# A change to a kernel

A Trainium2 kernel in Tile. Each change is traced through the code before it is run; then its result is given, and at the end why.

## The inputs

From the reference program:

~~~python
kernel_name = 'mk_prb_d1_jaxref_r4_38b7f1'
~~~

The reference program's inputs, by name, type and shape:

~~~text
L0_attn_x: float32 [2, 2048, 256]
L0_attn_time_decay: float32 [256]
L0_attn_time_first: float32 [256]
L0_attn_key_w: float32 [256, 256]
L0_attn_value_w: float32 [256, 256]
L0_attn_recep_w: float32 [256, 256]
L0_attn_out_w: float32 [256, 256]
L0_ffn_gate_w: float32 [8, 256]
L0_ffn_gate_b: float32 [8]
L0_ffn_w1: float32 [8, 256, 256]
L0_ffn_b1: float32 [8, 256]
L0_ffn_w3: float32 [8, 256, 256]
L0_ffn_b3: float32 [8, 256]
L0_ffn_w2: float32 [8, 256, 256]
L0_ffn_b2: float32 [8, 256]
L0_ffn_ws1: float32 [512, 256]
L0_ffn_bs1: float32 [512]
L0_ffn_ws3: float32 [512, 256]
L0_ffn_bs3: float32 [512]
L0_ffn_ws2: float32 [256, 512]
L0_ffn_bs2: float32 [256]
~~~

## The kernel

This version passes the check below.

~~~python
from contextlib import ExitStack
import concourse.bass as bass
import concourse.tile as tile
from concourse import mybir
from concourse.bass import ts
from concourse.masks import make_identity
from concourse._compat import with_exitstack
F32 = mybir.dt.float32
AF = mybir.ActivationFunctionType
ALU = mybir.AluOpType
AX = mybir.AxisListType
PSUM = bass.MemoryType.PSUM
P = 128
B, T, C = 2, 2048, 256
E = 8
I = 256
SI = 512
W = 512
NSTEP = T // W
NC = C // P
NT = W // P
NI = I // P
NSI = SI // P
EPS = 1e-5
V_B1, V_B3, V_BS1, V_BS3, V_TD, V_TF = 0, E * NI, 2 * E * NI, 2 * E * NI + NSI, 2 * E * NI + 2 * NSI, 2 * E * NI + 2 * NSI + NC
NV = V_TF + NC
@with_exitstack
def rwkv_moe_kernel(
    ctx: ExitStack,
    tc: tile.TileContext,
    x: bass.AP,
    vecs: bass.AP,
    w_gate: bass.AP,
    b_gate: bass.AP,
    w_attn: bass.AP,
    w_exp: bass.AP,
    b_out: bass.AP,
    w_sh13: bass.AP,
    w_sh2: bass.AP,
    out: bass.AP,
):
    nc = tc.nc
    const = ctx.enter_context(tc.tile_pool(name="const", bufs=1))
    two = ctx.enter_context(tc.tile_pool(name="two", bufs=2))
    four = ctx.enter_context(tc.tile_pool(name="four", bufs=4))
    one = ctx.enter_context(tc.tile_pool(name="one", bufs=1))
    ps_h = ctx.enter_context(tc.tile_pool(name="ps_h", bufs=4, space=PSUM))
    ps_o = ctx.enter_context(tc.tile_pool(name="ps_o", bufs=2, space=PSUM))
    ps_p = ctx.enter_context(tc.tile_pool(name="ps_p", bufs=2, space=PSUM))
    def fixed(shape, name):
        return const.tile(shape, F32, tag=name, name=name)
    def load_x(s):
        tiles = []
        for b in range(B):
            xt = four.tile([P, NT, C], F32, tag="x", name=f"x_{s}_{b}")
            nc.sync.dma_start(xt, x[b, ts(s, W), :].rearrange("(n p) c -> p n c", p=P))
            tiles.append(xt)
        return tiles
    xs = {0: load_x(0)}
    vec = fixed([P, NV], "vec")
    nc.sync.dma_start(vec, vecs)
    wg = fixed([P, NC, E], "wg")
    nc.sync.dma_start(wg, w_gate.rearrange("p (k e) -> p k e", k=NC))
    bg = fixed([P, E], "bg")
    nc.sync.dma_start(bg, b_gate.partition_broadcast(P))
    wa = {}
    for n, name in enumerate(("wv", "wr", "wo")):
        wa[name] = fixed([P, NC, C], name)
        nc.sync.dma_start(wa[name], w_attn[n].rearrange("p (k d) -> p k d", k=NC))
    we = []
    for e in range(E):
        t = fixed([P, 3, NC, C], f"we{e}")
        nc.sync.dma_start(t, w_exp[e].rearrange("p (m k d) -> p m k d", m=3, k=NC))
        we.append(t)
    ws13 = fixed([P, 2, NC, SI], "ws13")
    nc.sync.dma_start(ws13, w_sh13.rearrange("p (m k i) -> p m k i", m=2, k=NC))
    ws2 = fixed([P, NSI, C], "ws2")
    nc.sync.dma_start(ws2, w_sh2.rearrange("p (k d) -> p k d", k=NSI))
    bo = fixed([P, C], "bo")
    nc.gpsimd.memset(bo, 0.0)
    nc.sync.dma_start(bo[: E + 1, :], b_out)
    ident = fixed([P, P], "ident")
    make_identity(nc, ident)
    zero = fixed([P, 1], "zero")
    nc.gpsimd.memset(zero, 0.0)
    eps = fixed([P, 1], "eps")
    nc.gpsimd.memset(eps, EPS)
    rev = fixed([P, E], "rev")
    for e in range(E):
        nc.gpsimd.memset(rev[:, e : e + 1], float(E - e))
    pad = fixed([P, B * NT, P], "pad")
    nc.gpsimd.memset(pad, 0.0)
    nc.gpsimd.memset(pad[:, :, E : E + 1], 1.0)
    tdp = fixed([P, NC], "tdp")
    nc.vector.tensor_scalar(tdp, vec[:, V_TD : V_TD + NC], 0.0, None, ALU.max)
    st_pp = fixed([P, NC], "st_pp")
    nc.gpsimd.memset(st_pp, -10000.0)
    st_bb = fixed([P, NC], "st_bb")
    nc.gpsimd.memset(st_bb, 0.0)
    st_aa = fixed([P, B, NC], "st_aa")
    nc.gpsimd.memset(st_aa, 0.0)
    xnT, rw, gate, gateT = {}, {}, {}, {}
    def norm(s):
        stats = two.tile([P, B * NT, 6], F32, tag="stats", name=f"stats_{s}")
        mv = two.tile([P, B * NT, 2], F32, tag="mv", name=f"mv_{s}")
        for b in range(B):
            for n in range(NT):
                nc.vector.bn_stats(stats[:, b * NT + n, :], xs[s][b][:, n, :])
                nc.vector.bn_aggr(mv[:, b * NT + n, :], stats[:, b * NT + n, :])
        rstd = two.tile([P, B * NT], F32, tag="rstd", name=f"rstd_{s}")
        nc.scalar.activation(rstd, mv[:, :, 1], AF.Sqrt, bias=eps)
        nc.vector.reciprocal(rstd, rstd)
        for b in range(B):
            yield
            xT = four.tile([P, NC, W], F32, tag="xnT", name=f"xnT_{s}_{b}")
            xnT[s, b] = xT
            tp = [ps_p.tile([P, W], F32, tag="p", name=f"tp_{s}_{b}_{k}") for k in range(NC)]
            for n in range(NT):
                i = b * NT + n
                xn = four.tile([P, C], F32, tag="xn", name=f"xn_{s}_{i}")
                nc.vector.tensor_scalar(
                    xn, xs[s][b][:, n, :], mv[:, i, 0:1], rstd[:, i : i + 1], ALU.subtract, ALU.mult
                )
                for k in range(NC):
                    nc.tensor.transpose(tp[k][:, ts(n, P)], xn[:, ts(k, P)], ident)
            for k in range(NC):
                nc.scalar.copy(xT[:, k, :], tp[k])
    def router(s):
        G = B * NT
        lp = ps_p.tile([P, G, E], F32, tag="p", name=f"lp_{s}")
        for b in range(B):
            for n in range(NT):
                for k in range(NC):
                    nc.tensor.matmul(
                        lp[:, b * NT + n, :], xnT[s, b][:, k, ts(n, P)], wg[:, k, :],
                        start=(k == 0), stop=(k == NC - 1),
                    )
        def small(name, cols=E):
            return two.tile([P, G, cols] if cols > 1 else [P, G], F32, tag=name, name=f"{name}_{s}")
        def over_e(a):
            return a.unsqueeze(2).to_broadcast([P, G, E])
        revb = rev.unsqueeze(1).to_broadcast([P, G, E])
        sc, eq, first, second, rest = (small(n) for n in ("sc", "eq", "first", "second", "rest"))
        m, q = small("m", 1), small("q", 1)
        nc.vector.tensor_tensor(sc, lp, bg.unsqueeze(1).to_broadcast([P, G, E]), ALU.add)
        nc.vector.tensor_reduce(m, sc, AX.X, ALU.max)
        nc.vector.tensor_tensor(sc, sc, over_e(m), ALU.subtract)
        nc.scalar.activation(sc, sc, AF.Exp)
        nc.vector.tensor_reduce(q, sc, AX.X, ALU.add)
        nc.vector.reciprocal(q, q)
        nc.vector.tensor_tensor(sc, sc, over_e(q), ALU.mult)
        def best(of, which):
            nc.vector.tensor_reduce(m, of, AX.X, ALU.max)
            nc.vector.tensor_tensor(eq, of, over_e(m), ALU.is_equal)
            nc.vector.tensor_tensor(eq, eq, revb, ALU.mult)
            nc.vector.tensor_reduce(q, eq, AX.X, ALU.max)
            nc.vector.tensor_tensor(which, revb, over_e(q), ALU.is_equal)
        best(sc, first)
        nc.vector.scalar_tensor_tensor(rest, first, -2.0, sc, ALU.mult, ALU.add)
        best(rest, second)
        g = small("gate")
        nc.vector.tensor_tensor(first, first, second, ALU.add)
        nc.vector.tensor_tensor(g, first, sc, ALU.mult)
        gate[s] = g
        nc.vector.tensor_copy(pad[:, :, :E], g)
        yield
        for b in range(B):
            gp = ps_p.tile([P, W], F32, tag="p", name=f"gp_{s}_{b}")
            for n in range(NT):
                nc.tensor.transpose(gp[:, ts(n, P)], pad[:, b * NT + n, :], ident)
            gT = four.tile([P, W], F32, tag="gT", name=f"gT_{s}_{b}")
            nc.scalar.copy(gT, gp)
            gateT[s, b] = gT
    def decay(s, c):
        td, tf = vec[:, V_TD + c : V_TD + c + 1], vec[:, V_TF + c : V_TF + c + 1]
        def wide(name, pool=two, cols=W):
            return pool.tile([P, cols], F32, tag=name, name=f"{name}_{s}_{c}")
        pp = wide("pp", one, W + 1)
        nc.gpsimd.tensor_copy(pp[:, 0:1], st_pp[:, c : c + 1])
        nc.vector.tensor_tensor_scan(
            pp[:, 1:], tdp[:, c : c + 1].to_broadcast([P, W]), zero.to_broadcast([P, W]),
            pp[:, 0:1], ALU.add, ALU.add,
        )
        nc.gpsimd.tensor_copy(st_pp[:, c : c + 1], pp[:, W:])
        was, now = pp[:, :W], pp[:, 1:]
        e1, e2, e1b, e2b = wide("e1"), wide("e2"), wide("e1b"), wide("e2b")
        nc.gpsimd.tensor_tensor(e1b, was, now, ALU.subtract)
        nc.scalar.activation(e1b, e1b, AF.Exp)
        nc.vector.scalar_tensor_tensor(e2b, was, td, now, ALU.add, ALU.subtract)
        nc.scalar.activation(e2b, e2b, AF.Exp)
        d = wide("d", one)
        nc.vector.scalar_tensor_tensor(d, was, tf, was, ALU.add, ALU.subtract)
        nc.gpsimd.tensor_scalar(e1, d, 0.0, None, ALU.max)
        nc.scalar.activation(e1, e1, AF.Exp, scale=-1.0)
        nc.gpsimd.tensor_scalar(e2, d, 0.0, None, ALU.min)
        nc.scalar.activation(e2, e2, AF.Exp)
        bb = wide("bb", one, W + 1)
        nc.gpsimd.tensor_copy(bb[:, 0:1], st_bb[:, c : c + 1])
        nc.vector.tensor_tensor_scan(bb[:, 1:], e1b, e2b, bb[:, 0:1], ALU.mult, ALU.add)
        nc.gpsimd.tensor_copy(st_bb[:, c : c + 1], bb[:, W:])
        den = wide("den", one)
        nc.gpsimd.tensor_tensor(den, e1, bb[:, :W], ALU.mult)
        nc.vector.tensor_tensor(den, den, e2, ALU.add)
        nc.vector.tensor_scalar(den, den, 1e-6, None, ALU.add)
        nc.vector.reciprocal(den, den)
        nc.vector.scalar_tensor_tensor(e1, e1, 0.5, den, ALU.mult, ALU.mult)
        nc.vector.scalar_tensor_tensor(e2, e2, 0.5, den, ALU.mult, ALU.mult)
        return e1, e2, e1b, e2b
    def attention(s):
        for b in range(B):
            rw[s, b] = four.tile([P, NC, W], F32, tag="rw", name=f"rw_{s}_{b}")
        for c in range(NC):
            of_state, of_v, e1b, e2b = decay(s, c)
            for b in range(B):
                yield
                def wide(name, pool=two, cols=W):
                    return pool.tile([P, cols], F32, tag=name, name=f"{name}_{s}_{b}_{c}")
                vr = []
                for name in ("wv", "wr"):
                    pt = ps_p.tile([P, W], F32, tag="p", name=f"{name}p_{s}_{b}_{c}")
                    for k in range(NC):
                        nc.tensor.matmul(
                            pt, wa[name][:, k, ts(c, P)], xnT[s, b][:, k, :],
                            start=(k == 0), stop=(k == NC - 1),
                        )
                    vr.append(pt)
                v, r = vr
                u = wide("u", one)
                nc.vector.tensor_tensor(u, e2b, v, ALU.mult)
                wkv = wide("wkv")
                nc.vector.tensor_tensor(wkv, of_v, v, ALU.mult)
                th = wide("th")
                nc.scalar.activation(th, r, AF.Tanh, scale=0.5)
                aa = wide("aa", two, W + 1)
                state = st_aa[:, b, c : c + 1]
                nc.gpsimd.tensor_copy(aa[:, 0:1], state)
                nc.vector.tensor_tensor_scan(aa[:, 1:], e1b, u, aa[:, 0:1], ALU.mult, ALU.add)
                nc.gpsimd.tensor_copy(state, aa[:, W:])
                nc.gpsimd.tensor_tensor(aa[:, :W], aa[:, :W], of_state, ALU.mult)
                nc.gpsimd.tensor_tensor(wkv, wkv, aa[:, :W], ALU.add)
                nc.vector.scalar_tensor_tensor(rw[s, b][:, c, :], th, 1.0, wkv, ALU.add, ALU.mult)
    def prep(s):
        if s + 1 < NSTEP:
            xs[s + 1] = load_x(s + 1)
        yield from norm(s)
        yield
        yield from router(s)
        yield
        yield from attention(s)
    def hidden(s, b, w1, w3, n_inner, b1, b3, name):
        xT = xnT[s, b]
        hT = (two if n_inner == NI else one).tile([P, n_inner, W], F32, tag=f"h{n_inner}", name=f"h_{name}")
        for i in range(n_inner):
            p1 = ps_h.tile([P, W], F32, tag="h", name=f"p1_{name}_{i}")
            p3 = ps_h.tile([P, W], F32, tag="h", name=f"p3_{name}_{i}")
            for pt, w in ((p1, w1), (p3, w3)):
                for k in range(NC):
                    nc.tensor.matmul(
                        pt, w[:, k, ts(i, P)], xT[:, k, :], start=(k == 0), stop=(k == NC - 1)
                    )
            si = two.tile([P, W], F32, tag="si", name=f"si_{name}_{i}")
            nc.scalar.activation(si, p1, AF.Silu, bias=vec[:, b1 + i : b1 + i + 1])
            nc.vector.scalar_tensor_tensor(
                hT[:, i, :], p3, vec[:, b3 + i : b3 + i + 1], si, ALU.add, ALU.mult
            )
        return hT
    accs = {}
    def expert(s, b, e):
        hT = hidden(
            s, b, we[e][:, 0], we[e][:, 1], NI, V_B1 + e * NI, V_B3 + e * NI, f"{s}_{b}_{e}"
        )
        def output():
            if e == 0:
                accs[s, b] = two.tile([P, NT, C], F32, tag="acc", name=f"acc_{s}_{b}")
            acc = accs[s, b]
            for half in range(NT // 2):
                po = ps_o.tile([P, 2, C], F32, tag="o", name=f"po_{s}_{b}_{e}_{half}")
                for j in range(2):
                    n = 2 * half + j
                    for i in range(NI):
                        nc.tensor.matmul(
                            po[:, j, :], hT[:, i, ts(n, P)], we[e][:, 2, i, :],
                            start=(i == 0), stop=(i == NI - 1),
                        )
                for j in range(2):
                    n = 2 * half + j
                    nc.vector.scalar_tensor_tensor(
                        acc[:, n, :], po[:, j, :], gate[s][:, b * NT + n, e : e + 1],
                        xs[s][b][:, n, :] if e == 0 else acc[:, n, :], ALU.mult, ALU.add,
                    )
        return output
    def shared(s, b):
        hT = hidden(s, b, ws13[:, 0], ws13[:, 1], NSI, V_BS1, V_BS3, f"{s}_{b}_s")
        def output():
            acc = accs.pop((s, b))
            for half in range(NT // 2):
                po = ps_o.tile([P, 2, C], F32, tag="o", name=f"po_{s}_{b}_s_{half}")
                for j in range(2):
                    n = ts(2 * half + j, P)
                    terms = [(gateT[s, b][:, n], bo)]
                    terms += [(rw[s, b][:, c, n], wa["wo"][:, c, :]) for c in range(NC)]
                    terms += [(hT[:, i, n], ws2[:, i, :]) for i in range(NSI)]
                    for i, (l, r) in enumerate(terms):
                        nc.tensor.matmul(
                            po[:, j, :], l, r, start=(i == 0), stop=(i == len(terms) - 1)
                        )
                both = acc[:, 2 * half : 2 * half + 2, :]
                nc.vector.tensor_tensor(both, po, both, ALU.add)
            nc.sync.dma_start(out[b, ts(s, W), :].rearrange("(n p) c -> p n c", p=P), acc)
        return output
    pending = None
    for _ in prep(0):
        pass
    for s in range(NSTEP):
        ahead = prep(s + 1) if s + 1 < NSTEP else iter(())
        for b in range(B):
            for e in range(E + 1):
                then = expert(s, b, e) if e < E else shared(s, b)
                if pending is not None:
                    pending()
                pending = then
                next(ahead, None)
        for _ in ahead:
            pass
    pending()
def kernel(**inputs):
    import numpy as _np
    import concourse.bacc as _bacc
    import concourse.tile as _tile
    from concourse import mybir as _mybir
    from concourse.bass_utils import run_bass_kernel_spmd as _run
    a = {name: _np.asarray(v) for name, v in inputs.items()}
    attn = {n: a[f"L0_attn_{n}"] for n in ("x", "time_decay", "time_first", "value_w", "recep_w", "out_w")}
    ffn = {n[len("L0_ffn_") :]: v for n, v in a.items() if n.startswith("L0_ffn_")}
    def weights(w):
        o, i = w.shape
        return w.T.reshape(i // P, P, o).transpose(1, 0, 2).reshape(P, -1)
    def columns(v):
        return v.reshape(-1, P).T
    cat = _np.concatenate
    arrays = {
        "x": attn["x"],
        "vecs": cat(
            [columns(v) for v in (ffn["b1"], ffn["b3"], ffn["bs1"], ffn["bs3"], attn["time_decay"], attn["time_first"])],
            axis=1,
        ),
        "w_gate": weights(ffn["gate_w"]),
        "b_gate": ffn["gate_b"],
        "w_attn": _np.stack([weights(attn[n]) for n in ("value_w", "recep_w", "out_w")]),
        "w_exp": _np.stack(
            [cat([weights(ffn[n][e]) for n in ("w1", "w3", "w2")], axis=1) for e in range(E)]
        ),
        "b_out": cat([ffn["b2"], ffn["bs2"][None, :]], axis=0),
        "w_sh13": cat([weights(ffn["ws1"]), weights(ffn["ws3"])], axis=1),
        "w_sh2": weights(ffn["ws2"]),
    }
    nc = _bacc.Bacc("TRN2", target_bir_lowering=False, num_devices=1)
    fed, args = {}, []
    for name, v in arrays.items():
        v = _np.ascontiguousarray(v)
        fed[f"in_{name}_dram"] = v
        args.append(nc.dram_tensor(f"in_{name}_dram", v.shape, _mybir.dt.from_np(v.dtype), kind="ExternalInput").ap())
    args.append(nc.dram_tensor("out_0_dram", (B, T, C), F32, kind="ExternalOutput").ap())
    with _tile.TileContext(nc) as tc:
        rwkv_moe_kernel(tc, *args)
    r = _run(nc, [fed], core_ids=[0])
    return r.results[0]["out_0_dram"]
~~~

## The check

Each version is built for the chip and then run in the instruction-level simulator with its race detector on. The run must end, and the outputs must be finite and agree with the reference within bounds. A version can fail by a data race, a semaphore race, a deadlock, NaN or inf, wrong values, a read of memory that it has not written, or a refusal by the build. The simulator fills memory that was never written with NaN and refuses most reads of bytes that still belong to an earlier tile. Tile gives a tile its slot at its first write; tiles of one tag take their slots in the order in which the code first writes them, while other ready work may be reordered; a deadlock over slots is found when the kernel is built.

## Change 1, to the kernel above

~~~diff
--- before.py
+++ after.py
@@ -2,14 +2,18 @@
 import concourse.bass as bass
 import concourse.tile as tile
 from concourse import mybir
+from concourse.ap import dram_disjoint_views
 from concourse.bass import ts
 from concourse.masks import make_identity
 from concourse._compat import with_exitstack
 F32 = mybir.dt.float32
+I32 = mybir.dt.int32
+U32 = mybir.dt.uint32
 AF = mybir.ActivationFunctionType
 ALU = mybir.AluOpType
 AX = mybir.AxisListType
 PSUM = bass.MemoryType.PSUM
+ENG = mybir.EngineType
 P = 128
 B, T, C = 2, 2048, 256
 E = 8
@@ -22,6 +26,9 @@
 NI = I // P
 NSI = SI // P
 EPS = 1e-5
+NCH = B * NSTEP
+G = NCH * NT
+TILES = 2 * B * T // P + E - 1
 V_B1, V_B3, V_BS1, V_BS3, V_TD, V_TF = 0, E * NI, 2 * E * NI, 2 * E * NI + NSI, 2 * E * NI + 2 * NSI, 2 * E * NI + 2 * NSI + NC
 NV = V_TF + NC
 @with_exitstack
@@ -41,46 +48,68 @@
 ):
     nc = tc.nc
     const = ctx.enter_context(tc.tile_pool(name="const", bufs=1))
+    one = ctx.enter_context(tc.tile_pool(name="one", bufs=1))
     two = ctx.enter_context(tc.tile_pool(name="two", bufs=2))
     four = ctx.enter_context(tc.tile_pool(name="four", bufs=4))
-    one = ctx.enter_context(tc.tile_pool(name="one", bufs=1))
+    p_x = ctx.enter_context(tc.tile_pool(name="p_x", bufs=3))
+    p_rw = ctx.enter_context(tc.tile_pool(name="p_rw", bufs=6))
+    p_xT = ctx.enter_context(tc.tile_pool(name="p_xT", bufs=NCH))
+    p_u = ctx.enter_context(tc.tile_pool(name="p_u", bufs=12))
     ps_h = ctx.enter_context(tc.tile_pool(name="ps_h", bufs=4, space=PSUM))
     ps_o = ctx.enter_context(tc.tile_pool(name="ps_o", bufs=2, space=PSUM))
     ps_p = ctx.enter_context(tc.tile_pool(name="ps_p", bufs=2, space=PSUM))
-    def fixed(shape, name):
-        return const.tile(shape, F32, tag=name, name=name)
-    def load_x(s):
-        tiles = []
-        for b in range(B):
-            xt = four.tile([P, NT, C], F32, tag="x", name=f"x_{s}_{b}")
-            nc.sync.dma_start(xt, x[b, ts(s, W), :].rearrange("(n p) c -> p n c", p=P))
-            tiles.append(xt)
-        return tiles
-    xs = {0: load_x(0)}
+    def fixed(shape, name, dtype=F32):
+        return const.tile(shape, dtype, tag=name, name=name)
+    def u(shape, name, dtype=F32):
+        return p_u.tile(shape, dtype, tag="u", name=name)
+    def rows(t, c):
+        return t[c % B, ts(c // B, W), :].rearrange("(n p) c -> p n c", p=P)
+    def flat(t, c):
+        return t[ts(c, W), :].rearrange("(n p) c -> p n c", p=P)
+    def chunk(src, name):
+        t = p_x.tile([P, NT, C], F32, tag="x", name=name)
+        nc.sync.dma_start(t, src)
+        return t
+    xn_d = nc.dram_tensor("xn_d", [B * T, C], F32, kind="Internal").ap()
+    part_d = nc.dram_tensor("part_d", [B * T, C], F32, kind="Internal").ap()
+    bias_d = nc.dram_tensor("bias_d", [2 * E * NI, P], F32, kind="Internal").ap()
+    xs_d = nc.dram_tensor("xs_d", [TILES * P, C], F32, kind="Internal").ap()
+    ys_d = nc.dram_tensor("ys_d", [TILES * P, C], F32, kind="Internal").ap()
+    xs_views = dram_disjoint_views(xs_d, 2 * G)
     vec = fixed([P, NV], "vec")
     nc.sync.dma_start(vec, vecs)
+    first = {c: chunk(rows(x, c), f"x_{c}") for c in range(2)}
     wg = fixed([P, NC, E], "wg")
     nc.sync.dma_start(wg, w_gate.rearrange("p (k e) -> p k e", k=NC))
     bg = fixed([P, E], "bg")
     nc.sync.dma_start(bg, b_gate.partition_broadcast(P))
-    wa = {}
-    for n, name in enumerate(("wv", "wr", "wo")):
-        wa[name] = fixed([P, NC, C], name)
-        nc.sync.dma_start(wa[name], w_attn[n].rearrange("p (k d) -> p k d", k=NC))
-    we = []
-    for e in range(E):
-        t = fixed([P, 3, NC, C], f"we{e}")
-        nc.sync.dma_start(t, w_exp[e].rearrange("p (m k d) -> p m k d", m=3, k=NC))
-        we.append(t)
     ws13 = fixed([P, 2, NC, SI], "ws13")
     nc.sync.dma_start(ws13, w_sh13.rearrange("p (m k i) -> p m k i", m=2, k=NC))
+    wa = {}
+    def load_attn():
+        for n, name in enumerate(("wv", "wr", "wo")):
+            wa[name] = fixed([P, NC, C], name)
+            nc.sync.dma_start(wa[name], w_attn[n].rearrange("p (k d) -> p k d", k=NC))
     ws2 = fixed([P, NSI, C], "ws2")
-    nc.sync.dma_start(ws2, w_sh2.rearrange("p (k d) -> p k d", k=NSI))
-    bo = fixed([P, C], "bo")
-    nc.gpsimd.memset(bo, 0.0)
-    nc.sync.dma_start(bo[: E + 1, :], b_out)
+    we = fixed([P, E, 3, NC, C], "we")
+    b2 = fixed([P, E, C], "b2")
+    bs2 = fixed([P, C], "bs2")
+    b13 = fixed([P, E, 2, I], "b13")
+    def load_late():
+        nc.sync.dma_start(ws2, w_sh2.rearrange("p (k d) -> p k d", k=NSI))
+        nc.sync.dma_start(bs2, b_out[E, :].partition_broadcast(P))
+        for e in range(E):
+            nc.sync.dma_start(we[:, e], w_exp[e].rearrange("p (m k d) -> p m k d", m=3, k=NC))
+            nc.sync.dma_start(b2[:, e, :], b_out[e, :].partition_broadcast(P))
     ident = fixed([P, P], "ident")
     make_identity(nc, ident)
+    ones = fixed([P, P], "ones")
+    nc.gpsimd.memset(ones, 1.0)
+    before = fixed([P, P], "before")
+    nc.gpsimd.memset(before, 1.0)
+    nc.gpsimd.affine_select(
+        out=before, in_=before, pattern=[[1, P]], compare_op=ALU.is_gt, fill=0.0, base=0, channel_multiplier=-1
+    )
     zero = fixed([P, 1], "zero")
     nc.gpsimd.memset(zero, 0.0)
     eps = fixed([P, 1], "eps")
@@ -88,9 +117,8 @@
     rev = fixed([P, E], "rev")
     for e in range(E):
         nc.gpsimd.memset(rev[:, e : e + 1], float(E - e))
-    pad = fixed([P, B * NT, P], "pad")
-    nc.gpsimd.memset(pad, 0.0)
-    nc.gpsimd.memset(pad[:, :, E : E + 1], 1.0)
+    starts = fixed([P, TILES], "starts")
+    nc.gpsimd.iota(starts, pattern=[[P, TILES]], base=0, channel_multiplier=0, allow_small_or_imprecise_dtypes=True)
     tdp = fixed([P, NC], "tdp")
     nc.vector.tensor_scalar(tdp, vec[:, V_TD : V_TD + NC], 0.0, None, ALU.max)
     st_pp = fixed([P, NC], "st_pp")
@@ -99,49 +127,60 @@
     nc.gpsimd.memset(st_bb, 0.0)
     st_aa = fixed([P, B, NC], "st_aa")
     nc.gpsimd.memset(st_aa, 0.0)
-    xnT, rw, gate, gateT = {}, {}, {}, {}
-    def norm(s):
-        stats = two.tile([P, B * NT, 6], F32, tag="stats", name=f"stats_{s}")
-        mv = two.tile([P, B * NT, 2], F32, tag="mv", name=f"mv_{s}")
-        for b in range(B):
-            for n in range(NT):
-                nc.vector.bn_stats(stats[:, b * NT + n, :], xs[s][b][:, n, :])
-                nc.vector.bn_aggr(mv[:, b * NT + n, :], stats[:, b * NT + n, :])
-        rstd = two.tile([P, B * NT], F32, tag="rstd", name=f"rstd_{s}")
+    score = [fixed([P, G], f"score{w}") for w in range(2)]
+    slot = [fixed([P, G], f"slot{w}", I32) for w in range(2)]
+    owner = fixed([P, TILES], "owner", I32)
+    xnT, rw, hid, sums = {}, {}, {}, {}
+    lp = ps_o.tile([P, G, E], F32, tag="o", name="lp")
+    def norm(c):
+        xt = first.pop(c) if c in first else chunk(rows(x, c), f"x_{c}")
+        stats = two.tile([P, NT, 6], F32, tag="stats", name=f"stats_{c}")
+        mv = two.tile([P, NT, 2], F32, tag="mv", name=f"mv_{c}")
+        for n in range(NT):
+            nc.vector.bn_stats(stats[:, n, :], xt[:, n, :])
+            nc.vector.bn_aggr(mv[:, n, :], stats[:, n, :])
+        rstd = two.tile([P, NT], F32, tag="rstd", name=f"rstd_{c}")
         nc.scalar.activation(rstd, mv[:, :, 1], AF.Sqrt, bias=eps)
         nc.vector.reciprocal(rstd, rstd)
-        for b in range(B):
-            yield
-            xT = four.tile([P, NC, W], F32, tag="xnT", name=f"xnT_{s}_{b}")
-            xnT[s, b] = xT
-            tp = [ps_p.tile([P, W], F32, tag="p", name=f"tp_{s}_{b}_{k}") for k in range(NC)]
-            for n in range(NT):
-                i = b * NT + n
-                xn = four.tile([P, C], F32, tag="xn", name=f"xn_{s}_{i}")
-                nc.vector.tensor_scalar(
-                    xn, xs[s][b][:, n, :], mv[:, i, 0:1], rstd[:, i : i + 1], ALU.subtract, ALU.mult
+        xT = p_xT.tile([P, NC, W], F32, tag="xnT", name=f"xnT_{c}")
+        xnT[c] = xT
+        tp = [ps_p.tile([P, W], F32, tag="p", name=f"tp_{c}_{k}") for k in range(NC)]
+        for n in range(NT):
+            nc.vector.tensor_scalar(
+                xt[:, n, :], xt[:, n, :], mv[:, n, 0:1], rstd[:, n : n + 1], ALU.subtract, ALU.mult
+            )
+            for k in range(NC):
+                nc.tensor.transpose(tp[k][:, ts(n, P)], xt[:, n, ts(k, P)], ident)
+        nc.sync.dma_start(flat(xn_d, c), xt)
+        for k in range(NC):
+            nc.scalar.copy(xT[:, k, :], tp[k])
+        yield
+        for n in range(NT):
+            for k in range(NC):
+                nc.tensor.matmul(
+                    lp[:, c * NT + n, :], xT[:, k, ts(n, P)], wg[:, k, :], start=(k == 0), stop=(k == NC - 1)
                 )
-                for k in range(NC):
-                    nc.tensor.transpose(tp[k][:, ts(n, P)], xn[:, ts(k, P)], ident)
-            for k in range(NC):
-                nc.scalar.copy(xT[:, k, :], tp[k])
-    def router(s):
-        G = B * NT
-        lp = ps_p.tile([P, G, E], F32, tag="p", name=f"lp_{s}")
-        for b in range(B):
-            for n in range(NT):
-                for k in range(NC):
-                    nc.tensor.matmul(
-                        lp[:, b * NT + n, :], xnT[s, b][:, k, ts(n, P)], wg[:, k, :],
-                        start=(k == 0), stop=(k == NC - 1),
-                    )
-        def small(name, cols=E):
-            return two.tile([P, G, cols] if cols > 1 else [P, G], F32, tag=name, name=f"{name}_{s}")
+    def biases():
+        bp = ps_p.tile([2 * E * NI, P], F32, tag="p", name="bp")
+        nc.tensor.transpose(bp, vec[:, : 2 * E * NI], ident)
+        bt = one.tile([2 * E * NI, P], F32, tag="bt", name="bt")
+        nc.scalar.copy(bt, bp)
+        nc.sync.dma_start(bias_d, bt)
+        for m in range(2):
+            part = bias_d[ts(m, E * NI), :].rearrange("(e i) p -> e (i p)", e=E)
+            nc.sync.dma_start(b13[:, :, m, :], part.partition_broadcast(P))
+    def route():
+        def ge(name):
+            return u([P, G, E], name)
         def over_e(a):
             return a.unsqueeze(2).to_broadcast([P, G, E])
+        def small(name, shape=(P, E)):
+            return one.tile(list(shape), F32, tag=name, name=name)
         revb = rev.unsqueeze(1).to_broadcast([P, G, E])
-        sc, eq, first, second, rest = (small(n) for n in ("sc", "eq", "first", "second", "rest"))
-        m, q = small("m", 1), small("q", 1)
+        sc, eq, one1, one2 = (ge(n) for n in ("sc", "eq", "one1", "one2"))
+        both = u([P, E, G], "both")
+        rest = both.rearrange("p e g -> p (e g)").rearrange("p (g e) -> p g e", e=E)
+        m, q = small("m", (P, G)), small("q", (P, G))
         nc.vector.tensor_tensor(sc, lp, bg.unsqueeze(1).to_broadcast([P, G, E]), ALU.add)
         nc.vector.tensor_reduce(m, sc, AX.X, ALU.max)
         nc.vector.tensor_tensor(sc, sc, over_e(m), ALU.subtract)
@@ -149,33 +188,81 @@
         nc.vector.tensor_reduce(q, sc, AX.X, ALU.add)
         nc.vector.reciprocal(q, q)
         nc.vector.tensor_tensor(sc, sc, over_e(q), ALU.mult)
-        def best(of, which):
-            nc.vector.tensor_reduce(m, of, AX.X, ALU.max)
-            nc.vector.tensor_tensor(eq, of, over_e(m), ALU.is_equal)
+        yield
+        def best(of, which, top):
+            nc.vector.tensor_reduce(top, of, AX.X, ALU.max)
+            nc.vector.tensor_tensor(eq, of, over_e(top), ALU.is_equal)
             nc.vector.tensor_tensor(eq, eq, revb, ALU.mult)
             nc.vector.tensor_reduce(q, eq, AX.X, ALU.max)
             nc.vector.tensor_tensor(which, revb, over_e(q), ALU.is_equal)
-        best(sc, first)
-        nc.vector.scalar_tensor_tensor(rest, first, -2.0, sc, ALU.mult, ALU.add)
-        best(rest, second)
-        g = small("gate")
-        nc.vector.tensor_tensor(first, first, second, ALU.add)
-        nc.vector.tensor_tensor(g, first, sc, ALU.mult)
-        gate[s] = g
-        nc.vector.tensor_copy(pad[:, :, :E], g)
+        best(sc, one1, score[0])
+        nc.vector.scalar_tensor_tensor(rest, one1, -2.0, sc, ALU.mult, ALU.add)
+        best(rest, one2, score[1])
         yield
-        for b in range(B):
-            gp = ps_p.tile([P, W], F32, tag="p", name=f"gp_{s}_{b}")
-            for n in range(NT):
-                nc.tensor.transpose(gp[:, ts(n, P)], pad[:, b * NT + n, :], ident)
-            gT = four.tile([P, W], F32, tag="gT", name=f"gT_{s}_{b}")
-            nc.scalar.copy(gT, gp)
-            gateT[s, b] = gT
+        nc.vector.tensor_tensor(
+            both, one1.rearrange("p g e -> p e g"), one2.rearrange("p g e -> p e g"), ALU.add
+        )
+        run = u([P, E, G], "run")
+        nc.vector.tensor_tensor_scan(
+            run.rearrange("p e g -> p (e g)"), both.rearrange("p e g -> p (e g)"),
+            zero.to_broadcast([P, E * G]), 0.0, ALU.add, ALU.add,
+        )
+        last = small("last")
+        nc.vector.tensor_copy(last, run[:, :, G - 1])
+        cp = ps_p.tile([P, 2, E], F32, tag="p", name="cp")
+        nc.tensor.matmul(cp[:, 0, :], ones, last, start=True, stop=True)
+        nc.tensor.matmul(cp[:, 1, :], before, last, start=True, stop=True)
+        upto = small("upto", (P, 3, E))
+        nc.vector.tensor_copy(upto[:, :2, :], cp)
+        nc.vector.tensor_copy(upto[:, 2, :], last)
+        each = small("each", (P, 3, E))
+        nc.vector.tensor_copy(each[:, :, 0:1], upto[:, :, 0:1])
+        nc.vector.tensor_tensor(each[:, :, 1:], upto[:, :, 1:], upto[:, :, : E - 1], ALU.subtract)
+        room_i = one.tile([P, E], I32, tag="room_i", name="room_i")
+        nc.vector.tensor_scalar(room_i, each[:, 0, :], float(P - 1), None, ALU.add)
+        nc.vector.tensor_scalar(room_i, room_i, 7, 7, ALU.logical_shift_right, ALU.logical_shift_left)
+        room = small("room")
+        nc.vector.tensor_copy(room, room_i)
+        end = small("end")
+        nc.vector.tensor_tensor_scan(end, room, zero.to_broadcast([P, E]), 0.0, ALU.add, ALU.add)
+        off = small("off")
+        nc.vector.tensor_tensor(off, end, room, ALU.subtract)
+        nc.vector.tensor_tensor(off, off, each[:, 1, :], ALU.add)
+        nc.vector.tensor_tensor(off, off, upto[:, 2, :], ALU.subtract)
+        nc.vector.tensor_tensor(off, off, each[:, 2, :], ALU.add)
+        nc.vector.tensor_scalar(off, off, -1.0, None, ALU.add)
+        nc.vector.tensor_tensor(run, run, off.unsqueeze(2).to_broadcast([P, E, G]), ALU.add)
+        for which, to in zip((one1, one2), slot):
+            nc.vector.tensor_tensor(eq, which, run.rearrange("p e g -> p g e"), ALU.mult)
+            nc.vector.tensor_reduce(q, eq, AX.X, ALU.add)
+            nc.vector.tensor_copy(to, q)
+        yield
+        past = p_x.tile([P, TILES, E], F32, tag="x", name="past")
+        nc.vector.tensor_tensor(
+            past, end.unsqueeze(1).to_broadcast([P, TILES, E]),
+            starts.unsqueeze(2).to_broadcast([P, TILES, E]), ALU.is_le,
+        )
+        count = small("count", (P, TILES))
+        nc.vector.tensor_reduce(count, past, AX.X, ALU.add)
+        nc.vector.tensor_scalar(owner, count, float(E - 1), None, ALU.min)
+    def scatter(c):
+        xt = chunk(flat(xn_d, c), f"xr_{c}")
+        for n in range(NT):
+            g = c * NT + n
+            for w in range(2):
+                nc.gpsimd.indirect_dma_start(
+                    out=xs_views[2 * g + w],
+                    out_offset=bass.IndirectOffsetOnAxis(ap=slot[w][:, g : g + 1], axis=0),
+                    in_=xt[:, n, :],
+                    in_offset=None,
+                )
+            if n % 2:
+                yield
     def decay(s, c):
         td, tf = vec[:, V_TD + c : V_TD + c + 1], vec[:, V_TF + c : V_TF + c + 1]
-        def wide(name, pool=two, cols=W):
-            return pool.tile([P, cols], F32, tag=name, name=f"{name}_{s}_{c}")
-        pp = wide("pp", one, W + 1)
+        def wide(name, cols=W):
+            return one.tile([P, cols], F32, tag=name, name=f"{name}_{s}_{c}")
+        pp = wide("pp", W + 1)
         nc.gpsimd.tensor_copy(pp[:, 0:1], st_pp[:, c : c + 1])
         nc.vector.tensor_tensor_scan(
             pp[:, 1:], tdp[:, c : c + 1].to_broadcast([P, W]), zero.to_broadcast([P, W]),
@@ -188,17 +275,16 @@
         nc.scalar.activation(e1b, e1b, AF.Exp)
         nc.vector.scalar_tensor_tensor(e2b, was, td, now, ALU.add, ALU.subtract)
         nc.scalar.activation(e2b, e2b, AF.Exp)
-        d = wide("d", one)
-        nc.vector.scalar_tensor_tensor(d, was, tf, was, ALU.add, ALU.subtract)
-        nc.gpsimd.tensor_scalar(e1, d, 0.0, None, ALU.max)
+        nc.vector.scalar_tensor_tensor(e2, was, tf, was, ALU.add, ALU.subtract)
+        nc.gpsimd.tensor_scalar(e1, e2, 0.0, None, ALU.max)
         nc.scalar.activation(e1, e1, AF.Exp, scale=-1.0)
-        nc.gpsimd.tensor_scalar(e2, d, 0.0, None, ALU.min)
+        nc.gpsimd.tensor_scalar(e2, e2, 0.0, None, ALU.min)
         nc.scalar.activation(e2, e2, AF.Exp)
-        bb = wide("bb", one, W + 1)
+        bb = wide("bb", W + 1)
         nc.gpsimd.tensor_copy(bb[:, 0:1], st_bb[:, c : c + 1])
         nc.vector.tensor_tensor_scan(bb[:, 1:], e1b, e2b, bb[:, 0:1], ALU.mult, ALU.add)
         nc.gpsimd.tensor_copy(st_bb[:, c : c + 1], bb[:, W:])
-        den = wide("den", one)
+        den = wide("den")
         nc.gpsimd.tensor_tensor(den, e1, bb[:, :W], ALU.mult)
         nc.vector.tensor_tensor(den, den, e2, ALU.add)
         nc.vector.tensor_scalar(den, den, 1e-6, None, ALU.add)
@@ -206,123 +292,217 @@
         nc.vector.scalar_tensor_tensor(e1, e1, 0.5, den, ALU.mult, ALU.mult)
         nc.vector.scalar_tensor_tensor(e2, e2, 0.5, den, ALU.mult, ALU.mult)
         return e1, e2, e1b, e2b
+    decays = {}
     def attention(s):
-        for b in range(B):
-            rw[s, b] = four.tile([P, NC, W], F32, tag="rw", name=f"rw_{s}_{b}")
-        for c in range(NC):
-            of_state, of_v, e1b, e2b = decay(s, c)
+        for ch in range(NC):
+            if (s, ch) not in decays:
+                decays[s, ch] = decay(s, ch)
+                yield
+            of_state, of_v, e1b, e2b = decays.pop((s, ch))
             for b in range(B):
-                yield
-                def wide(name, pool=two, cols=W):
-                    return pool.tile([P, cols], F32, tag=name, name=f"{name}_{s}_{b}_{c}")
+                c = B * s + b
+                def wide(name, cols=W):
+                    return one.tile([P, cols], F32, tag=name, name=f"{name}_{c}_{ch}")
                 vr = []
                 for name in ("wv", "wr"):
-                    pt = ps_p.tile([P, W], F32, tag="p", name=f"{name}p_{s}_{b}_{c}")
+                    pt = ps_p.tile([P, W], F32, tag="p", name=f"{name}p_{c}_{ch}")
                     for k in range(NC):
                         nc.tensor.matmul(
-                            pt, wa[name][:, k, ts(c, P)], xnT[s, b][:, k, :],
-                            start=(k == 0), stop=(k == NC - 1),
+                            pt, wa[name][:, k, ts(ch, P)], xnT[c][:, k, :], start=(k == 0), stop=(k == NC - 1)
                         )
                     vr.append(pt)
                 v, r = vr
-                u = wide("u", one)
-                nc.vector.tensor_tensor(u, e2b, v, ALU.mult)
+                uu = wide("uu")
+                nc.vector.tensor_tensor(uu, e2b, v, ALU.mult)
                 wkv = wide("wkv")
                 nc.vector.tensor_tensor(wkv, of_v, v, ALU.mult)
                 th = wide("th")
                 nc.scalar.activation(th, r, AF.Tanh, scale=0.5)
-                aa = wide("aa", two, W + 1)
-                state = st_aa[:, b, c : c + 1]
+                aa = wide("aa", W + 1)
+                state = st_aa[:, b, ch : ch + 1]
                 nc.gpsimd.tensor_copy(aa[:, 0:1], state)
-                nc.vector.tensor_tensor_scan(aa[:, 1:], e1b, u, aa[:, 0:1], ALU.mult, ALU.add)
+                nc.vector.tensor_tensor_scan(aa[:, 1:], e1b, uu, aa[:, 0:1], ALU.mult, ALU.add)
                 nc.gpsimd.tensor_copy(state, aa[:, W:])
                 nc.gpsimd.tensor_tensor(aa[:, :W], aa[:, :W], of_state, ALU.mult)
                 nc.gpsimd.tensor_tensor(wkv, wkv, aa[:, :W], ALU.add)
-                nc.vector.scalar_tensor_tensor(rw[s, b][:, c, :], th, 1.0, wkv, ALU.add, ALU.mult)
-    def prep(s):
-        if s + 1 < NSTEP:
-            xs[s + 1] = load_x(s + 1)
-        yield from norm(s)
-        yield
-        yield from router(s)
-        yield
-        yield from attention(s)
-    def hidden(s, b, w1, w3, n_inner, b1, b3, name):
-        xT = xnT[s, b]
-        hT = (two if n_inner == NI else one).tile([P, n_inner, W], F32, tag=f"h{n_inner}", name=f"h_{name}")
-        for i in range(n_inner):
-            p1 = ps_h.tile([P, W], F32, tag="h", name=f"p1_{name}_{i}")
-            p3 = ps_h.tile([P, W], F32, tag="h", name=f"p3_{name}_{i}")
-            for pt, w in ((p1, w1), (p3, w3)):
-                for k in range(NC):
+                rw[c, ch] = p_rw.tile([P, W], F32, tag="rw", name=f"rw_{c}_{ch}")
+                nc.vector.scalar_tensor_tensor(rw[c, ch], th, 1.0, wkv, ALU.add, ALU.mult)
+                yield
+    def hidden(c, i):
+        pts = []
+        for m in range(2):
+            pt = ps_h.tile([P, W], F32, tag="h", name=f"p{m}_{c}_{i}")
+            for k in range(NC):
+                nc.tensor.matmul(
+                    pt, ws13[:, m, k, ts(i, P)], xnT[c][:, k, :], start=(k == 0), stop=(k == NC - 1)
+                )
+            pts.append(pt)
+        si = u([P, W], f"si_{c}_{i}")
+        nc.scalar.activation(si, pts[0], AF.Silu, bias=vec[:, V_BS1 + i : V_BS1 + i + 1])
+        nc.vector.scalar_tensor_tensor(si, pts[1], vec[:, V_BS3 + i : V_BS3 + i + 1], si, ALU.add, ALU.mult)
+        hid[c, i] = si
+    def base(c):
+        t = chunk(rows(x, c), f"xb_{c}")
+        nc.gpsimd.tensor_tensor(t, t, bs2.unsqueeze(1).to_broadcast([P, NT, C]), ALU.add)
+        sums[c] = t
+    def dense_out(c):
+        terms = [(hid.pop((c, i)), ws2[:, i, :]) for i in range(NSI)]
+        terms += [(rw.pop((c, ch)), wa["wo"][:, ch, :]) for ch in range(NC)]
+        for half in range(NT // 2):
+            po = ps_o.tile([P, 2, C], F32, tag="o", name=f"po_{c}_{half}")
+            for j in range(2):
+                for i, (l, r) in enumerate(terms):
                     nc.tensor.matmul(
-                        pt, w[:, k, ts(i, P)], xT[:, k, :], start=(k == 0), stop=(k == NC - 1)
+                        po[:, j, :], l[:, ts(2 * half + j, P)], r, start=(i == 0), stop=(i == len(terms) - 1)
                     )
-            si = two.tile([P, W], F32, tag="si", name=f"si_{name}_{i}")
-            nc.scalar.activation(si, p1, AF.Silu, bias=vec[:, b1 + i : b1 + i + 1])
-            nc.vector.scalar_tensor_tensor(
-                hT[:, i, :], p3, vec[:, b3 + i : b3 + i + 1], si, ALU.add, ALU.mult
+            both = sums[c][:, 2 * half : 2 * half + 2, :]
+            nc.vector.tensor_tensor(both, po, both, ALU.add)
+            yield
+    rowsT, sorted_rows, acts, hidT, results = {}, {}, {}, {}, {}
+    which = {}
+    def tile_rows(j):
+        if j % 2 == 0:
+            n = min(2, TILES - j)
+            t = u([P, n, C], f"xs_{j}")
+            nc.sync.dma_start(t, xs_d[j * P : (j + n) * P, :].rearrange("(n p) c -> p n c", p=P))
+            sorted_rows[j // 2] = t
+        t = sorted_rows[j // 2]
+        tp = ps_p.tile([P, NC, P], F32, tag="p", name=f"xsp_{j}")
+        for k in range(NC):
+            nc.tensor.transpose(tp[:, k, :], t[:, j % 2, ts(k, P)], ident)
+        xT = two.tile([P, NC, P], F32, tag="xsT", name=f"xsT_{j}")
+        nc.scalar.copy(xT, tp)
+        rowsT[j] = xT
+    def tile_hidden(j):
+        ev = nc.values_load(
+            owner[0:1, j : j + 1], engines=[ENG.PE, ENG.DVE], min_val=0, max_val=E - 1,
+            skip_runtime_bounds_check_because="a count of experts, held to the last one",
+        )
+        which[j] = ev
+        xT = rowsT.pop(j)
+        ph = ps_h.tile([P, 2, I], F32, tag="h", name=f"ph_{j}")
+        for k in range(NC):
+            nc.tensor.matmul(
+                ph, xT[:, k, :], we[:, bass.ds(ev, 1), 0:2, k, :], start=(k == 0), stop=(k == NC - 1)
             )
-        return hT
-    accs = {}
-    def expert(s, b, e):
-        hT = hidden(
-            s, b, we[e][:, 0], we[e][:, 1], NI, V_B1 + e * NI, V_B3 + e * NI, f"{s}_{b}_{e}"
-        )
-        def output():
-            if e == 0:
-                accs[s, b] = two.tile([P, NT, C], F32, tag="acc", name=f"acc_{s}_{b}")
-            acc = accs[s, b]
-            for half in range(NT // 2):
-                po = ps_o.tile([P, 2, C], F32, tag="o", name=f"po_{s}_{b}_{e}_{half}")
-                for j in range(2):
-                    n = 2 * half + j
-                    for i in range(NI):
-                        nc.tensor.matmul(
-                            po[:, j, :], hT[:, i, ts(n, P)], we[e][:, 2, i, :],
-                            start=(i == 0), stop=(i == NI - 1),
-                        )
-                for j in range(2):
-                    n = 2 * half + j
-                    nc.vector.scalar_tensor_tensor(
-                        acc[:, n, :], po[:, j, :], gate[s][:, b * NT + n, e : e + 1],
-                        xs[s][b][:, n, :] if e == 0 else acc[:, n, :], ALU.mult, ALU.add,
-                    )
-        return output
-    def shared(s, b):
-        hT = hidden(s, b, ws13[:, 0], ws13[:, 1], NSI, V_BS1, V_BS3, f"{s}_{b}_s")
-        def output():
-            acc = accs.pop((s, b))
-            for half in range(NT // 2):
-                po = ps_o.tile([P, 2, C], F32, tag="o", name=f"po_{s}_{b}_s_{half}")
-                for j in range(2):
-                    n = ts(2 * half + j, P)
-                    terms = [(gateT[s, b][:, n], bo)]
-                    terms += [(rw[s, b][:, c, n], wa["wo"][:, c, :]) for c in range(NC)]
-                    terms += [(hT[:, i, n], ws2[:, i, :]) for i in range(NSI)]
-                    for i, (l, r) in enumerate(terms):
-                        nc.tensor.matmul(
-                            po[:, j, :], l, r, start=(i == 0), stop=(i == len(terms) - 1)
-                        )
-                both = acc[:, 2 * half : 2 * half + 2, :]
-                nc.vector.tensor_tensor(both, po, both, ALU.add)
-            nc.sync.dma_start(out[b, ts(s, W), :].rearrange("(n p) c -> p n c", p=P), acc)
-        return output
-    pending = None
-    for _ in prep(0):
-        pass
-    for s in range(NSTEP):
-        ahead = prep(s + 1) if s + 1 < NSTEP else iter(())
-        for b in range(B):
-            for e in range(E + 1):
-                then = expert(s, b, e) if e < E else shared(s, b)
-                if pending is not None:
-                    pending()
-                pending = then
-                next(ahead, None)
-        for _ in ahead:
+        h = u([P, 2, I], f"h_{j}")
+        nc.vector.tensor_tensor(h, ph, b13[:, bass.ds(ev, 1), :, :], ALU.add)
+        si = two.tile([P, I], F32, tag="sis", name=f"sis_{j}")
+        nc.scalar.activation(si, h[:, 0, :], AF.Silu)
+        nc.vector.tensor_tensor(si, si, h[:, 1, :], ALU.mult)
+        acts[j] = si
+    def tile_hiddenT(j):
+        si = acts.pop(j)
+        tp = ps_p.tile([P, NI, P], F32, tag="p", name=f"hsp_{j}")
+        for i in range(NI):
+            nc.tensor.transpose(tp[:, i, :], si[:, ts(i, P)], ident)
+        hT = two.tile([P, NI, P], F32, tag="hsT", name=f"hsT_{j}")
+        nc.scalar.copy(hT, tp)
+        hidT[j] = hT
+    def tile_out(j):
+        ev, hT = which.pop(j), hidT.pop(j)
+        po = ps_o.tile([P, C], F32, tag="o", name=f"pos_{j}")
+        for i in range(NI):
+            nc.tensor.matmul(po, hT[:, i, :], we[:, bass.ds(ev, 1), 2, i, :], start=(i == 0), stop=(i == NI - 1))
+        n = min(2, TILES - j // 2 * 2)
+        if j % 2 == 0:
+            results[j // 2] = u([P, n, C], f"ys_{j}")
+        y = results[j // 2]
+        nc.vector.tensor_tensor(y[:, j % 2, :], po, b2[:, bass.ds(ev, 1), :], ALU.add)
+        if j % 2 == n - 1:
+            j0 = j // 2 * 2
+            nc.sync.dma_start(ys_d[j0 * P : (j0 + n) * P, :].rearrange("(n p) c -> p n c", p=P), y)
+    def combine(c):
+        for n in range(NT):
+            g = c * NT + n
+            for w in range(2):
+                y = four.tile([P, C], F32, tag="y", name=f"y_{g}_{w}")
+                nc.gpsimd.indirect_dma_start(
+                    out=y, out_offset=None, in_=ys_d,
+                    in_offset=bass.IndirectOffsetOnAxis(ap=slot[w][:, g : g + 1], axis=0),
+                )
+                nc.vector.scalar_tensor_tensor(
+                    sums[c][:, n, :], y, score[w][:, g : g + 1], sums[c][:, n, :], ALU.mult, ALU.add
+                )
+            yield
+    FIRST = 5
+    def chain(*gens):
+        for gen in gens:
+            yield from gen
+    def drain(gen):
+        for _ in gen:
             pass
-    pending()
+    def norms(chunks):
+        for c in chunks:
+            yield from norm(c)
+            yield
+    decays[0, 0] = decay(0, 0)
+    drain(norms(range(2)))
+    early = chain(norms(range(2, NCH)), route())
+    for i in range(6):
+        hidden(i // NSI, i % NSI)
+        next(early, None)
+        next(early, None)
+        if i == 3:
+            load_attn()
+            load_late()
+    drain(early)
+    hidden(1, 2)
+    hidden(1, 3)
+    biases()
+    base(0)
+    drain(attention(0))
+    scat = chain(*(scatter(c) for c in range(NCH)))
+    att = chain(attention(1), attention(2))
+    for c in range(FIRST):
+        if c >= B:
+            for i in range(NSI):
+                hidden(c, i)
+                next(att, None)
+                next(scat, None)
+        for _ in dense_out(c):
+            next(scat, None)
+            if c < B:
+                next(att, None)
+        nc.sync.dma_start(flat(part_d, c), sums.pop(c))
+        if c + 1 < FIRST:
+            base(c + 1)
+    drain(scat)
+    drain(att)
+    att = attention(NSTEP - 1)
+    tile_rows(0)
+    tile_rows(1)
+    for j in range(TILES + 2):
+        if j < TILES:
+            tile_hidden(j)
+        if j >= 2:
+            tile_out(j - 2)
+        if j + 2 < TILES:
+            tile_rows(j + 2)
+        if 1 <= j <= TILES:
+            tile_hiddenT(j - 1)
+        if j % 12 == 6:
+            next(att, None)
+    drain(att)
+    def finish(c):
+        if c < FIRST:
+            sums[c] = chunk(flat(part_d, c), f"part_{c}")
+        else:
+            base(c)
+        yield from combine(c)
+        if c < FIRST:
+            nc.sync.dma_start(rows(out, c), sums.pop(c))
+    late = [c for c in range(FIRST, NCH)]
+    fin = chain(*(finish(c) for c in (5, 0, 6, 1, 7, 2, 3, 4)))
+    for c in late:
+        for i in range(NSI):
+            hidden(c, i)
+            next(fin, None)
+            next(fin, None)
+        for _ in dense_out(c):
+            pass
+        nc.sync.dma_start(rows(out, c), sums.pop(c))
+    drain(fin)
 def kernel(**inputs):
     import numpy as _np
     import concourse.bacc as _bacc
~~~

### Trace

1. Hunks in order.
 - Constants: NCH = 8, G = 32, TILES = 2·4096/128 + 7 = 71.
 - Pools: new p_x (3), p_rw (6), p_xT (8), p_u (12); PSUM stays 4 + 2 + 2 banks.
 - DRAM: Internal tensors xn_d, part_d, bias_d, xs_d [9088, 256] and ys_d [9088, 256], plus 64 views of xs_d.
 - Weights: one `we` tile; b2, bs2 and b13 broadcast; `pad` and `bo` gone; `ones`, `before`, `starts` new.
 - norm: per chunk, normalizes in place, stores to xn_d, writes its router logits to one `lp` bank.
 - route: top two per token, slot numbers, tile owners. scatter: 64 indirect DMAs into xs_d.
 - decay and attention: single-buffered work tiles, rw per (chunk, channel block).
 - hidden, base, dense_out: shared expert and attention output. tile_*: 71 expert tiles with a register-indexed expert. combine: gathers from ys_d.

2. Does SBUF hold it? In bytes per partition, padded to 32.
 - const, large: we 49152, b13 16384, ws13 8192, b2 8192, wa 6144, ws2 4096, bs2 1024, three squares 1536 = 94720.
 - const, small: vec 192, wg 64, bg 32, zero 32, eps 32, rev 32, starts 288, tdp/st_pp/st_bb/st_aa 128, score 256, slot 256, owner 288 = 1600.
 - one: bt 512, m and q 256, last 32, upto 96, each 96, room_i/room/end/off 128, count 288 = 1408; pp, bb, aa 3·2080; e1, e2, e1b, e2b, den, uu, wkv, th 8·2048; 24032 in all.
 - two: 320 + 6144 = 6464. four: 4096. p_x 12288, p_rw 12288, p_xT 32768, p_u 24576.
 - Sum: 96320 + 24032 + 6464 + 4096 + 12288 + 12288 + 32768 + 24576 = 212832. The Trainium skill's SBUF page leaves about 208 KiB, 212992 bytes. It fits.

3. Can p_u's 12 slots lock? Six `hidden` calls precede the drain of route: 6 live `si`. Route writes sc, eq, one1, one2, both, run: 6 more, 12 in all. `hidden(1, 2)` then needs a slot; sc and the others end inside route, whose generator is drained earlier in code. No cycle. In the tile loop, xs pairs, h and ys pairs keep fewer alive.

4. Can p_rw's 6 slots lock? attention(0) fills 4. In c = 0, two `next(att)` give decay(1,0) and rw[2,0]: 5. In c = 1 come rw[3,0], the 6th, and decay(1,1). In c = 2, after dense_out(0) and (1) have been written, rw[2,1], rw[3,1], a decay and rw[4,0]: 5 live. In c = 3: rw[5,0], decay, rw[4,1], rw[5,1], with c = 3, 4, 5 live: 6. The last attention adds 4 to chunk 5's 2: exactly 6. Both blocks of each chunk exist before its dense_out.

5. p_x: at `base(c + 1)` the old sums has been stored by the earlier line `nc.sync.dma_start(flat(part_d, c), sums.pop(c))`; one scatter chunk is live beside it. In the last phase fin advances 8 steps per late chunk: finish(5) and finish(0) in turn, so sums[5] is set before `dense_out(5)`. At most two long-lived tiles sit in three slots.

6. PSUM: `lp` takes one "o" bank until sc is formed, and no other "o" tile is written before that. Its groups run one after another, k = 0 with start then k = 1, so a later start clears bits of finished groups only. `cp` likewise. Banks total 8.

7. Is slot arithmetic right? run counts over (e, g) in a partition. `before` keeps p < m, so cp[:,1] counts earlier partitions. off = end − room + each1 − upto2 + each2 − 1, hence run + off is segment start + earlier partitions + own rank from 0. `rest` aliases `both`, but its last read is in best(rest, ...), before `both` is written. room adds 127, then shifts by 7 right and left in int32: a multiple of 128. Owner counts ends ≤ 128·j, capped at 7. These values hold.

8. bias_d: bp is [32, 128], rows e·2 + i, re-read as e (i p): 256 per expert. `we[:, ds, 0:2, k, :]` gives 512 columns, one bank. The last tile j = 70 has n = 1 and stores at j % 2 == 0. Decay reusing e2 for d reads it for e1 before the min overwrites it. What dram_disjoint_views records for the later xs_d read is not printed; no verdict rests on it.

9. Who writes every byte of xs_d before tile_rows reads it? The only writers are the scatters: 32 groups × 2 × 128 rows = 8192 distinct rows. The reader is `nc.sync.dma_start(t, xs_d[j * P : (j + n) * P, :]...)` for j = 0..70: 71·128 = 9088 rows. So 896 rows at least are read with no write, whatever the routing: the tails behind each expert's count and any tiles past the last segment. No memset or zeroing DMA of xs_d is in the code, and kind="Internal" brings no input data.

10. Does anything keep those rows harmless? The slots point only at real rows, so combine never gathers a padding row of ys_d. Yet the padding passes `nc.tensor.transpose(tp[:, k, :], t[:, j % 2, ...], ident)`, the matmul, the bias add and Silu. In the first matmul a padding token is its own output row, so it stays apart there. In tile_hiddenT the tokens are the contracted partitions: the Trainium skill's TensorE page gives out = in.T @ identity, under which NaN times 0 would spread a padding row to the real tokens of that tile. If the transpose merely moves data, outputs stay clean, but the unwritten rows have still been read and NaN is on the way.

11. Weighing. Space, slots, PSUM groups and indexing close, with no spare slot. The forecast fault is the read of at least 896 unwritten rows of xs_d, certain under any routing, met first in tile_rows at the first tile that has a tail. The same fault could be reported as NaN on the way; the cause is the unwritten read. The remaining doubt is whether the check treats Internal DRAM padding, never gathered, as harmless.

Verdict before the run: it reads memory that it has not written, or goes out of bounds (chance of passing: 40 in 100).

### Result

The version produced NaN or inf.

~~~text
NonfiniteError: xs_d has 40448 nan elements, 61.71875%
~~~

## Trying a fix

Step 9 found this fault. The 40448 NaN elements of xs_d are 158 rows of 256; at 61.71875% the read spans 65536 elements, 256 rows, which is one two-tile load in tile_rows. Its padding rows need finite values before the scatters.

~~~diff
--- before.py
+++ after.py
@@ -128,4 +128,9 @@
     st_aa = fixed([P, B, NC], "st_aa")
     nc.gpsimd.memset(st_aa, 0.0)
+    blank = p_x.tile([P, NT, C], F32, tag="x", name="blank")
+    nc.gpsimd.memset(blank, 0.0)
+    for j in range(0, TILES, NT):
+        n = min(NT, TILES - j)
+        nc.sync.dma_start(xs_d[j * P : (j + n) * P, :].rearrange("(n p) c -> p n c", p=P), blank[:, :n, :])
     score = [fixed([P, G], f"score{w}") for w in range(2)]
     slot = [fixed([P, G], f"slot{w}", I32) for w in range(2)]
~~~

Eighteen stores zero all 9088 rows, 17 of four tiles and one of three, so every padding row is finite. The tile `blank` takes the third p_x slot beside x_0 and x_1 and adds no SBUF bytes. The risk is the order of the zeroing before scatters through `xs_views`; reuse of the slot by the norm chunks, on which the slot numbers depend, probably orders it as well. A later fault may have been hidden. Chance of passing: 77 in 100.

The patched version passed the check.

The run confirms that zeroing all rows cures the fault; it was not run on a chip. The padding now holds zeros, and the scatters stay as they were. That slot reuse orders zeroing before scatters was not tested alone. Given up: `blank` takes one of the three `p_x` slots while its stores run, so a later norm chunk may wait.

## Why change 1 failed

The deciding rule is the check's: memory never written is NaN, and a load that covers it is refused, even where nothing uses the result later. Before the change no such rows existed, since each expert ran on whole chunks normalized from `x`.

On a chip the rows would hold leftover bytes. `combine` never gathers them, but the transposes contract over the tokens of a tile, the padding among them. Harm there is unclear and not run.

The trace in hindsight. Steps 9 and 10 decided it, and step 11 foresaw that the read could be reported as NaN. Step 10 names tile_hiddenT for the contracted tokens, but the transpose in tile_rows contracts them too. Step 11's remaining doubt is settled: padding that is never gathered still fails the check. The space total of 212832 bytes recounts correctly, and the patched version adds nothing to it, because `blank` shares the tag "x".

To carry over. When tokens are scattered into segments padded to whole tiles and the tiles are then loaded whole, count the rows written against the rows read, and look for the write that fills the padding before the first load.
